# A change to a kernel

A Trainium2 kernel in Tile. Each change is traced through the code before it is run; then its result is given, and at the end why.

## The inputs

The reference program's inputs, by name, type and shape:

~~~text
x: float32 [8, 2048, 64]
adj: float32 [2048, 2048]
L0_gnn_H: float32 [2048, 64]
L0_gnn_W: float32 [64, 64]
L0_gnn_W_ind: float32 [64, 64]
L0_gnn_a_node: float32 [64]
L0_gnn_a_gn: float32 [64]
L0_gnn_a_ge: float32 [64]
L0_gnn_fcW: float32 [64, 128]
L0_gnn_fcb: float32 [128]
L0_gnn_av: float32 [128]
L1_gnn_W: float32 [64, 64]
L1_gnn_a: float32 [128, 1]
L2_gnn_intervention_value: float32 [1, 64]
L2_gnn_W1: float32 [64, 128]
L2_gnn_b1: float32 [64]
L2_gnn_W2: float32 [64, 64]
L2_gnn_b2: float32 [64]
L3_gnn_embedding: float32 [2048, 16]
L3_gnn_weight: float32 [16, 3, 64, 64]
L3_gnn_bias: float32 [16, 64]
~~~

## The kernel

This version passes the check below. Parts that the changes do not touch are left out, as marked.

~~~python
from contextlib import ExitStack
import concourse.bass as bass
import concourse.tile as tile
from concourse import mybir
from concourse._compat import with_exitstack
from concourse.masks import make_identity
FP = mybir.dt.float32
FR = mybir.dt.float32r
AF = mybir.ActivationFunctionType
OP = mybir.AluOpType
AX = mybir.AxisListType
PSUM = bass.MemoryType.PSUM
DRAM = bass.MemoryType.DRAM
P = 128
B, N, F = 8, 2048, 64
E = 64
NP = B // 2
NT = N // P
CW = 512
NCW = N // CW
NEG = -1e30
EPS = 1e-5
def half(b2):
    return slice(b2 * 64, (b2 + 1) * 64)
def cols(c, w=CW):
    return slice(c * w, (c + 1) * w)
# ... lines 27 to 32 left out
):
    nc = tc.nc
    mm = nc.tensor.matmul
    keep = ctx.enter_context(tc.tile_pool(name="keep", bufs=1))
    dram = ctx.enter_context(tc.tile_pool(name="dram", bufs=1, space=DRAM))
# ... lines 38 to 46 left out
    for b2 in range(2):
        nc.vector.memset(blk[half(b2), half(b2)], 1.0)
        nc.vector.memset(avg[half(b2), half(b2)], 1.0 / F)
    eps = keep.tile([P, 1], FP, name="eps")
# ... lines 51 to 53 left out
        for b2 in range(2):
            nc.sync.dma_start(out=c[half(b2), :], in_=src)
        return c
    def block_diag(pool, src, name):
        w = pool.tile([P, P], FP, name=name)
        nc.vector.memset(w, 0.0)
        for b2 in range(2):
            nc.sync.dma_start(out=w[half(b2), half(b2)], in_=src)
        return w
    def from_half(pool, col, name):
        ws = []
        for b2 in range(2):
# ... lines 66 to 70 left out
    def layer_norm_relu(dst, src, ps, sb, c, tags=("lnc", "lnq")):
        s = cols(c)
        mean = ps.tile([P, CW], FP, tag="ln", name="mean")
        mm(mean, avg, src[:, s], start=True, stop=True)
        xc = sb.tile([P, CW], FP, tag=tags[0], name="xc")
# ... lines 76 to 78 left out
        var = ps.tile([P, CW], FP, tag="ln", name="var")
        mm(var, avg, q, start=True, stop=True)
        nc.scalar.activation(q, var, AF.Sqrt, bias=eps)
# ... lines 82 to 84 left out
        tp = ps.tile([P, 4, P], FP, tag=tag, name="tp")
# ... lines 86 to 89 left out
    xs = ExitStack()
# ... lines 91 to 97 left out
    with ExitStack() as l0:
        w0 = l0.enter_context(tc.tile_pool(name="w0", bufs=1))
        W = block_diag(w0, t["L0_gnn_W"], "W")
        W_ind = block_diag(w0, t["L0_gnn_W_ind"], "W_ind")
# ... lines 102 to 116 left out
        for b2 in range(2):
# ... lines 118 to 141 left out
            Y = ypool.tile([P, NT, NP, P], FP, name="Y")
            with ExitStack() as s1:
                hp = s1.enter_context(tc.tile_pool(name="hn", bufs=2))
# ... lines 145 to 147 left out
                    hn = hp.tile([P, N], FP, tag="hn", name="hn")
# ... lines 149 to 153 left out
                        py = ps.tile([P, 4, P], FP, tag="yy", name="py", bufs=2)
# ... lines 155 to 163 left out
                deg = ps.tile([P, CW], FP, tag="deg", name="deg", bufs=2)
                for g in range(4):
                    at = sp.tile([P, 4, CW], FP, tag="at", name="at")
# ... lines 167 to 201 left out
                    pa = ps.tile([P, CW], FP, tag="ps", name="pa")
# ... lines 203 to 210 left out
                den = sb.tile([P, 1], FP, tag="den", name="den")
# ... lines 212 to 217 left out
                    transpose_tiles(ps, "ps", hT[p], hN, g, nc.scalar.copy)
                    transpose_tiles(ps, "ps", al, alT, g, nc.vector.tensor_copy)
# ... lines 220 to 228 left out
            pe = ps.tile([P, 256], FP, tag="ps", name="pe")
# ... lines 230 to 235 left out
            pf = ps.tile([P, 2, 256], FP, tag="ps", name="pf")
# ... lines 237 to 240 left out
            pse = ps.tile([P, 2, B, 32], FP, tag="ps", name="pse")
# ... lines 242 to 247 left out
                st = sb.tile([P, B], FP, tag="st", name="st", bufs=6)
# ... lines 249 to 252 left out
                st = sb.tile([P, B], FP, tag="st", name="st", bufs=6)
# ... lines 254 to 256 left out
                tp = ps.tile([P, NP, P], FP, tag="pc", name="tpc")
# ... lines 258 to 262 left out
        with ExitStack() as s0:
            HW = N // 2
# ... lines 265 to 304 left out
                    acc = ps.tile([P, HW], FP, tag="acc", name="acc")
# ... lines 306 to 341 left out
    with ExitStack() as l1:
        w1 = l1.enter_context(tc.tile_pool(name="w1", bufs=1))
        W = block_diag(w1, t["L1_gnn_W"], "W1")
        a_src = w1.tile([P, 2], FP, name="a_src")
        nc.vector.memset(a_src, 0.0)
        for b2 in range(2):
# ... lines 348 to 353 left out
        with ExitStack() as s0:
            hp = s0.enter_context(tc.tile_pool(name="hn1", bufs=2))
# ... lines 356 to 358 left out
                hn = hp.tile([P, N], FP, tag="hn", name="hn")
# ... lines 360 to 365 left out
                    transpose_tiles(ps, "tp", hT[p], hN[:, :, p, :], c, nc.vector.tensor_copy)
# ... lines 367 to 384 left out
                den = sb.tile([P, 1], FP, tag="den", name="den", bufs=4)
# ... lines 386 to 393 left out
                    tp = ps.tile([P, 2, 2, P], FP, tag="tp", name="tp")
# ... lines 395 to 455 left out
        sb = s0.enter_context(tc.tile_pool(name="b3_sb", bufs=1))
        ps = s0.enter_context(tc.tile_pool(name="b3_ps", bufs=2, space=PSUM))
# ... lines 458 to 467 left out
    sb = ctx.enter_context(tc.tile_pool(name="p_sb", bufs=2))
    ps = ctx.enter_context(tc.tile_pool(name="p_ps", bufs=2, space=PSUM))
    def spread(vN, c):
        pe = ps.tile([P, CW], FP, tag="ln", name="pe")
        for m in range(NT):
            mm(pe, vN[:, m, :], aT[m][:, cols(c)], start=m == 0, stop=m == NT - 1)
        return pe
    for p in range(NP):
# ... lines 476 to 483 left out
            transpose_tiles(ps, "tp", v, vN, c, nc.scalar.copy)
        for step in range(3):
# ... lines 486 to 492 left out
                ph = ps.tile([P, CW], FP, tag="tp", name="ph")
# ... lines 494 to 497 left out
                pv = ps.tile([P, CW], FP, tag="tp", name="pv")
# ... lines 499 to 505 left out
                    transpose_tiles(ps, "tp", v, vN2, c, nc.vector.tensor_copy)
# ... lines 507 to 512 left out
            transpose_tiles(ps, "tp", z, zN, c, nc.scalar.copy)
# ... lines 514 to 517 left out
            transpose_tiles(ps, "tp", y1, yN, c, nc.scalar.copy)
        for c in range(NCW):
# ... lines 520 to 523 left out
            for k in range(4):
                i = 4 * c + k
                ns = slice(i * P, (i + 1) * P)
                px = ps.tile([P, P], FP, tag="tp", name="px")
                nc.tensor.transpose(px, xp[:, ns], ident)
                for h in range(2):
# ... lines 530 to 537 left out
                    pr = sb.tile([P, D3, F], FP, tag="pr", name="pr")
# ... lines 539 to 547 left out
SLOTS, NB = 512, 4
HN = N // 2
LN_EXP = "natural_log_exp_and_others"
class InOrder:
    def __init__(self, tc, engine):
        self.tc, self.engine = tc, engine
    def __getattr__(self, name):
        def issue(*args, **kw):
            self.tc.keep_in_program_order(getattr(self.engine, name)(*args, **kw))
        return issue
class Kit:
    def __init__(self, tc, t, pool):
        nc = self.nc = tc.nc
        self.tc, self.t, self.strict = tc, t, False
# ... lines 562 to 566 left out
        nc.vector.memset(self.avg, 0.0)
        for b2 in range(2):
# ... lines 569 to 578 stand in the diff
        for k in ("b1", "b2c", "ivc", "b1c"):
            setattr(self, k, pool.tile([P, 1], FP, name=f"{k}_f"))
        self.bad = pool.tile([P, 7 + NT * NCW], FP, name="bad")
        nc.vector.memset(self.bad, 0.0)
    def adj_rows(self, m, s):
        return self.t["adjT"][m * P : (m + 1) * P, s].bitcast(FR)
    def column(self, pool, src, name):
        c = pool.tile([P, 1], FP, name=name)
# ... lines 587 to 594 stand in the diff
            self.nc.sync.dma_start(out=w[half(b2), half(b2)], in_=src)
# ... lines 596 to 610 stand in the diff
        nc, t, mm = self.nc, self.t, self.nc.tensor.matmul
# ... lines 612 to 632 stand in the diff
        one = self.nc.tensor.matmul(*args, **kw)
        if self.strict:
            self.tc.keep_in_program_order(one)
    def turn(self, dst, src):
        one = self.nc.tensor.transpose(dst, src, self.ident)
        if self.strict:
            self.tc.keep_in_program_order(one)
    def use_ln_exp(self):
        self.tc.keep_in_program_order(self.nc.scalar.preload_act_table_set(LN_EXP))
    def norm_steps(self, dst, src, mean, var, xc, q):
        nc, mm = self.nc, self.mm
# ... lines 644 to 649 left out
        for c in range(n):
            if callable(var):
                var = var()
            mm(var[:, cols(c)], self.avg, q[:, cols(c)], start=True, stop=True)
        nc.scalar.activation(q, var, AF.Ln, bias=self.eps)
        nc.scalar.activation(q, q, AF.Exp, scale=-0.5)
        nc.vector.scalar_tensor_tensor(dst, xc, 0.0, q, op0=OP.max, op1=OP.mult)
        yield
    def norm(self, *tiles):
        for _ in self.norm_steps(*tiles):
            pass
def layer0(kit, hn, x1_dram, open_early, late_tile, between):
    tc, nc, t = kit.tc, kit.nc, kit.t
    mm = nc.tensor.matmul
    ident, ones, bad = kit.ident, kit.ones, kit.bad
    ctx = ExitStack()
    w0 = ctx.enter_context(tc.tile_pool(name="v0", bufs=1, reuse_waits="tile"))
    dram = ctx.enter_context(tc.tile_pool(name="h_dram", bufs=1, space=DRAM))
# ... lines 668 to 677 left out
    lst = sP.enter_context(tc.tile_pool(name="list", bufs=1, reuse_waits="tile"))
    Q = lst.tile([P, NT, 2, E], FR, name="Q")
    slot = lst.tile([P, SLOTS], FP, name="slot")
    mid = lst.tile([P, NT], FP, name="mid")
    width = lst.tile([P, NT], FP, name="width")
# ... lines 683 to 686 left out
    def features(i):
        hi = lst.tile([P, B * F + 2 * B], FR, tag="hhi", name="hhi", bufs=3)
        lo = lst.tile([P, B * F + 2 * B], FR, tag="hlo", name="hlo", bufs=3)
        nc.gpsimd.dma_start(out=hi, in_=hi_dram[i].bitcast(FR))
        nc.gpsimd.dma_start(out=lo, in_=lo_dram[i].bitcast(FR))
        return hi, lo
    with ExitStack() as sA:
        ypool = sA.enter_context(tc.tile_pool(name="yf", bufs=1, reuse_waits="tile"))
        M = ypool.tile([P, NT, 2, E], FP, name="M")
        MT = ypool.tile([E, N], FP, name="MT")
        agg = ypool.tile([P, B, F], FP, name="agg")
        Wx = ypool.tile([P, P + 4], FP, name="W0x")
        a_ge = ypool.tile([P, F], FP, name="a_gef")
# ... lines 700 to 707 stand in the diff
                nc.sync.dma_start(out=a2[half(b2), b2 : b2 + 1], in_=t["L0_gnn_a_node"])
                nc.sync.dma_start(out=a2[half(b2), 2 + b2 : 3 + b2], in_=t["L0_gnn_a_gn"])
            nc.sync.dma_start(out=a_ge, in_=t["L0_gnn_a_ge"].rearrange("f o -> o f").to_broadcast([P, F]))
            nc.sync.dma_start(out=fcb, in_=t["L0_gnn_fcb"])
            nc.sync.dma_start(out=av, in_=t["L0_gnn_av"])
            for b2 in range(2):
# ... lines 714 to 798 stand in the diff
            for h in range(2):
                nc.vector.tensor_copy(ones_r[:, half(h)], ones)
            BF_ = B * F
            pg = ps.tile([P, B, F], FP, tag="pg", name="pg")
# ... lines 803 to 826 stand in the diff
                deg = ps.tile([P, CW], FP, tag="ph", name="deg", bufs=2)
                for k in range(2):
                    mm(deg, ones_r, ds[:, k, :], start=k == 0, stop=k == 1)
                rdeg = sb.tile([P, CW], FP, tag="rdeg", name="rdeg", bufs=1)
                nc.vector.tensor_reduce(bad[:, 3 + c : 4 + c], deg, AX.X, OP.min)
                nc.vector.tensor_scalar(bad[:, 3 + c : 4 + c], bad[:, 3 + c : 4 + c], 0.5, None, op0=OP.is_lt)
                nc.vector.tensor_scalar(rdeg, deg, 1.0, 2.0, op0=OP.max, op1=OP.mult)
# ... lines 834 to 837 left out
            def members(i):
                held = []
                def begin():
                    hi = sb.tile([P, BF_ + 2 * B], FR, tag="hi", name="hi")
                    lo = sb.tile([P, BF_ + 2 * B], FR, tag="lo", name="lo")
# ... lines 843 to 848 left out
                def part(j):
                    hi, lo, es, hs = held
                    ph = ps.tile([P, 2, P + 4], FP, tag="ph", name="ph", bufs=2)
# ... lines 852 to 899 left out
                pt = ps.tile([P, NP, E], FP, tag="ph", name="pt", bufs=2)
# ... lines 901 to 921 left out
                ps_e = ps.tile([P, B], FP, tag="ph", name="ps_e", bufs=2)
# ... lines 923 to 937 left out
            def rows(c):
                e = kept[f"e{c}"] = sb.tile([16, CW], FP, tag="ev", name="eT", bufs=4)
                nc.sync.dma_start(out=e, in_=t["embT"][:, cols(c)])
            def biases(c):
                e = kept[f"e{c}"]
                pb = ps.tile([P, 4, P], FP, tag="ph", name="pb", bufs=2)
                for k in range(4):
                    mm(pb[:, k, :], e[:, k * P : (k + 1) * P], bw, start=True, stop=True)
# ... lines 946 to 962 stand in the diff
        loaded = [features(i) for i in range(2)]
    load_early = open_early()
    gT = hn
    with ExitStack() as s0:
        hot = s0.enter_context(tc.tile_pool(name="s_hot", bufs=2, reuse_waits="tile"))
        sb = s0.enter_context(tc.tile_pool(name="s_sb", bufs=2, reuse_waits="tile"))
        ps = s0.enter_context(tc.tile_pool(name="s_ps", bufs=1, space=PSUM, reuse_waits="tile"))
        V, A, G = InOrder(tc, nc.vector), InOrder(tc, nc.scalar), InOrder(tc, nc.gpsimd)
        mm = kit.mm
        flat = lambda a: a.rearrange("p b f -> p (b f)")
        ident_r = sb.tile([P, P], FR, name="ident_r", bufs=1)
        nc.vector.tensor_copy(ident_r, ident)
        tiles = [{} for i in range(NT)]
        def nodes(i):
            d = tiles[i]
            d["sT"] = hot.tile([P, SLOTS], FR, tag="sT", name="sT", bufs=3)
            tmp = hot.tile([P, SLOTS], FP, tag="tmp", name="tmp", bufs=1)
            A.activation(tmp, slot, AF.Abs, bias=mid[:, i : i + 1])
            G.tensor_scalar(d["sT"], tmp, width[:, i : i + 1], None, op0=OP.is_lt)
        def ranks(i):
            d = tiles[i]
            d["px"] = ps.tile([P, SLOTS], FP, tag="px", name="px", bufs=2)
            mm(d["px"], Q[:, i].rearrange("p h e -> p (h e)"), d["sT"], start=True, stop=True)
# ... lines 986 to 989 left out
        def turn(i):
            d = tiles[i]
            d["pt"] = ps.tile([P, NB, P], FP, tag="px", name="pts", bufs=2)
            for k in range(NB):
                mm(d["pt"][:, k, :], d["sT"][:, k * P : (k + 1) * P], ident_r, start=True, stop=True)
        def turned(i):
            d = tiles[i]
            d["S"] = sb.tile([P, NB, P], FP, tag="S", name="S", bufs=3)
            A.activation(d["S"], d.pop("pt"), AF.Copy)
# ... lines 999 to 1009 left out
            d["be"] = sb.tile([P, NB, B], FP, tag="be", name="be")
            d["wt"] = sb.tile([P, NB, B], FP, tag="wt", name="wt")
# ... lines 1012 to 1014 left out
        held = {}
# ... lines 1016 to 1032 left out
                mix, tiles[i]["be"][:, k, :, None].to_broadcast([P, B, F]), 1.0, pd, op0=OP.add, op1=OP.mult
# ... lines 1034 to 1040 left out
            G.tensor_tensor(mix, ex, tiles[i]["wt"][:, k, :, None].to_broadcast([P, B, F]), op=OP.mult)
# ... lines 1042 to 1063 left out
        for step in (nodes, ranks, edges, turn, turned, shares, shared):
# ... lines 1065 to 1068 left out
        kit.strict = True
        last = NB * NT
# ... lines 1071 to 1110 left out
        kit.strict = False
    sP.close()
    one = between(None)
    V, A = InOrder(tc, nc.vector), InOrder(tc, nc.scalar)
    mm = kit.mm
    with ExitStack() as s0:
        io = s0.enter_context(tc.tile_pool(name="o_io", bufs=9, reuse_waits="tile"))
        sb = s0.enter_context(tc.tile_pool(name="o_sb", bufs=2, reuse_waits="tile"))
        ps = s0.enter_context(tc.tile_pool(name="o_ps", bufs=2, space=PSUM, reuse_waits="tile"))
        chunks = [(p, c) for p in range(NP) for c in range(NCW)]
        ivs, ths, tgs, ccs, xs = {}, {}, {}, {}, []
# ... lines 1122 to 1161 left out
        kit.strict = False
        first(1)
        for c in range(NCW):
            xs.append(sb.tile([P, CW], FP, tag="x", name="xo", bufs=NCW))
# ... lines 1166 to 1168 left out
        for i in range(len(chunks) + 2):
# ... lines 1170 to 1183 left out
            if i in (1, 4, 8):
                p = 1 + i // 4
                nc.gpsimd.dma_start(out=x1_dram[p], in_=gT[p], accum_op=OP.add)
        for _ in steps:
            pass
    ctx.close()
class Layer1:
    def __init__(self, kit, x1_dram):
        tc, nc, t = kit.tc, kit.nc, kit.t
        self.kit, self.x1_dram = kit, x1_dram
        self.turn = 0
# ... lines 1195 to 1200 stand in the diff
        self.lasting = ExitStack()
        self.ps = l1.enter_context(tc.tile_pool(name="l1_ps", bufs=1, space=PSUM, reuse_waits="tile"))
    def neighbour_steps(self, p):
        kit, sb, ps, Wx = self.kit, self.sb, self.ps, self.kit.W1x
        nc, mm = kit.nc, kit.mm
        x1_dram, r_dram = self.x1_dram, self.r_dram
        keep = self.sb2
        sc = sb.tile([P, NT, 4], FP, tag="sc", name="sc", bufs=1)
        vd = keep.tile([P, NT, 2], FP, tag="vd", name="vd")
        wd = keep.tile([P, NT, 2], FP, tag="wd", name="wd")
        hS = None
        for c in range(NCW):
            x = sb.tile([P, CW], FP, tag="x", name="x1", bufs=1)
            nc.sync.dma_start(out=x, in_=x1_dram[p, :, cols(c)])
            mean = ps.tile([P, CW], FP, tag="ln", name="mean")
            var = ps.tile([P, CW], FP, tag="ln", name="var")
            xc = sb.tile([P, CW], FP, tag="xc", name="xc")
            q = sb.tile([P, CW], FP, tag="q", name="q", bufs=1)
            hn = xc
# ... lines 1220 to 1223 left out
            for g in range(2):
# ... lines 1225 to 1227 left out
                ph = ps.tile([P, 2, P + 4], FP, tag="h", name="ph")
# ... lines 1229 to 1242 left out
        pr = ps.tile([2 * NT, P], FP, tag="h", name="pr")
# ... lines 1244 to 1248 left out
    def first_neighbours(self, xs, V, A):
        kit, sb, ps = self.kit, self.sb, self.ps
        nc, mm = kit.nc, kit.mm
        sc = sb.tile([P, NT, 4], FP, tag="sc", name="sc", bufs=1)
        vd = sb.tile([P, NT, 2], FP, tag="vd", name="vd", bufs=1)
        wd = sb.tile([P, NT, 2], FP, tag="wd", name="wd", bufs=1)
# ... lines 1255 to 1257 left out
            xc = [sb.tile([P, CW], FP, tag="xc", name="xc") for k in range(2)]
            mean = [ps.tile([P, CW], FP, tag=g, name="mean") for g in ("ln", "h")]
# ... lines 1260 to 1268 left out
            var = [ps.tile([P, CW], FP, tag=g, name="var") for g in ("ln", "h")]
# ... lines 1270 to 1307 left out
        self.first = [self.scores(0, 0, None) for b2 in range(2)]
        for b2, r in enumerate(self.first):
# ... lines 1310 to 1316 left out
        pr = ps.tile([2 * NT, P], FP, tag="h", name="pr")
        kit.turn(pr, rs.rearrange("p b t -> p (b t)"))
        rr = sb.tile([2 * NT, P], FP, tag="rr", name="rr", bufs=1)
        V.tensor_copy(rr, pr)
        nc.sync.dma_start(out=self.r_dram[0].rearrange("b (t n) -> (b t) n", n=P), in_=rr)
        self.now = hS, vd, wd
        yield
    def scores(self, p, hf, b2):
        self.turn += 1
        r = (self.sb2 if self.turn % 3 == 0 else self.R).tile([P, HN], FP, tag="R", name="R", bufs=2 - (self.turn % 3 == 0))
        if b2 is None:
            return r
        one = self.kit.nc.sync.dma_start(
            out=r, in_=self.r_dram[p, b2 : b2 + 1, cols(hf, HN)].to_broadcast([P, HN])
        )
        if p == NP - 1:
# ... lines 1333 to 1339 stand in the diff
        self.first = None
        o = ps.tile([P, HN], FP, tag="o", name="o")
# ... lines 1342 to 1346 left out
        def sums(m, pts):
            for k in range(2):
                for b2 in range(2):
                    q = 32 * (2 * k + b2)
                    mm(
                        dn[q : q + 32, :], vd[:, m, b2 : b2 + 1].to_broadcast([P, 32]), pts[b2][:, cols(k)],
                        start=m == 0, stop=m == NT - 1, tile_position=(0, q),
                    )
        for m in range(NT):
            pts = []
            for b2 in range(2):
                pt = self.pt.tile([P, HN], FP, tag="pt", name="pt")
                nc.vector.scalar_tensor_tensor(
                    pt, R[b2], wd[:, m, b2 : b2 + 1], aT[m][:, s].bitcast(FP), op0=OP.max, op1=OP.mult
                )
                pts.append(pt)
            order = (features, sums)[:: -1 if m % 2 else 1]
            order[0](m, pts)
            between(m)
# ... lines 1366 to 1379 stand in the diff
            nc.scalar.activation(e, r, AF.Relu, scale=-1.0)
# ... lines 1381 to 1387 stand in the diff
        self.pt = self.lasting.enter_context(tc.tile_pool(name="att_pt", bufs=6, reuse_waits="tile"))
        self.sb2 = sb = l1.enter_context(tc.tile_pool(name="att_sb", bufs=2, reuse_waits="tile"))
        self.ps2 = l1.enter_context(tc.tile_pool(name="att_ps", bufs=2, space=PSUM, reuse_waits="tile"))
        kit.use_ln_exp()
        kit.strict = True
        ends, now = [], self.now
        for p in range(NP):
            last = p == NP - 1
            if last:
                self.near.close()
                self.R = l1.enter_context(tc.tile_pool(name="l1_late", bufs=2, reuse_waits="tile"))
            steps = following(self.ps, self.pt, self.lasting) if last else self.neighbour_steps(p + 1)
# ... lines 1400 to 1415 left out
class Weave:
# ... lines 1417 to 1420 left out
    def step(self, c):
        d = next(c[1], None)
        if d is None:
            self.chains.remove(c)
        else:
            c[0] = self.now + d
# ... lines 1427 to 1437 left out
class Layers23:
    def __init__(self, kit, x2_dram, x3_dram, out, part, ctx):
# ... lines 1440 to 1442 left out
        self.fin = self.ctx.enter_context(kit.tc.tile_pool(name="f_in", bufs=2, side="right", reuse_waits="tile"))
# ... lines 1444 to 1485 left out
def layers23(self, aT):
# ... lines 1487 to 1494 left out
    w2 = ctx.enter_context(tc.tile_pool(name="w2f", bufs=1, reuse_waits="tile"))
    sb = ctx.enter_context(tc.tile_pool(name="f_sb", bufs=2, reuse_waits="tile"))
    ps = ctx.enter_context(tc.tile_pool(name="f_ps", bufs=2, space=PSUM, reuse_waits="tile"))
# ... lines 1498 to 1517 left out
    LENT = (None, None, ("fold", 2), ("pr", 3))
# ... lines 1519 to 1533 left out
    def turned(v, c, lent=None):
        tp = ps.tile([P, 4, P], FP, tag="tp", name="tp")
        for k in range(4):
            m = 4 * c + k
            kit.turn(tp[:, k, :], v[:, m * P : (m + 1) * P])
        hi, lo = parts(lent)
        nc.scalar.copy(hi, tp)
        nc.vector.tensor_tensor(lo, tp, hi.bitcast(FP), op=OP.subtract)
        return hi, lo
# ... lines 1543 to 1555 left out
    def spread(acc, y, c, start, ms):
        for m in ms:
            weave.until(lambda: y[m // 4] is not None)
            for h, part in enumerate(y[m // 4]):
                mm(acc, part[:, m % 4, :], aT[m][:, cols(c)], start=start, stop=m == NT - 1 and h == 1)
                start = False
            weave.passed(0.47)
    def load(dst, src, c):
        nc.sync.dma_start(out=dst, in_=src[:, cols(c)])
        return dst
# ... lines 1566 to 1618 left out
    def weights(step):
        if step == 1:
            for h in range(2):
                nc.sync.dma_start(out=W3[half(h)], in_=t["L3_gnn_weight"])
            nc.sync.dma_start(out=emb, in_=t["L3_gnn_embedding"].rearrange("(t p) d -> p t d", p=P))
            return
        nc.vector.tensor_sub(W3[:, 0, :], W3[:, 0, :], W3[:, 2, :])
        nc.vector.tensor_scalar(W3[:, 2, :], W3[:, 2, :], 2.0, None, op0=OP.mult)
# ... lines 1627 to 1717 left out
):
# ... lines 1719 to 1721 left out
    with ExitStack() as s:
        keep = s.enter_context(tc.tile_pool(name="keep_f", bufs=1))
        dram = s.enter_context(tc.tile_pool(name="x_dram", bufs=1, space=DRAM))
# ... lines 1725 to 1727 left out
        low = s.enter_context(tc.tile_pool(name="hn_f", bufs=1, reuse_waits="tile"))
        hn = [low.tile([P, N], FP, tag=f"hn{p}", name=f"hn{p}") for p in range(NP)]
        aT, ahead = [None] * NT, []
        def load(m, a):
            nc.gpsimd.dma_start(out=a, in_=kit.adj_rows(m, slice(0, N)))
            aT[m] = a
        def early():
            high = s.enter_context(tc.tile_pool(name="adj_f", bufs=1, side="right", reuse_waits="tile"))
            return lambda m: m < NT - NP and load(m, high.tile([P, N], FR, name=f"aT{m}"))
        def late_tile(p):
            load(NT - NP + p, low.tile([P, N], FR, tag=f"hn{p}", name=f"aTl{p}"))
# ... lines 1739 to 1748 left out
        ps = s.enter_context(tc.tile_pool(name="flag_ps", bufs=1, space=PSUM))
        nc.vector.tensor_reduce(kit.bad[:, 0:1], kit.bad, AX.X, OP.add)
        pb = ps.tile([F, 1], FP, name="pbad")
        nc.tensor.matmul(pb, kit.ones, kit.bad[:, 0:1], start=True, stop=True)
        nc.vector.tensor_scalar(flag, pb[0:1, :], 0.5, None, op0=OP.is_lt)
    with tc.If(nc.values_load(flag[0:1, 0:1]) < 1):
        general(tc, t, out)
def layout(inputs):
    import numpy as np
# ... lines 1758 to 1763 stand in the diff
        "L1_gnn_WT": a["L1_gnn_W"].T,
        "HT": a["L0_gnn_H"].T,
        "embT": a["L3_gnn_embedding"].T,
        "L2_gnn_W1T": a["L2_gnn_W1"].T,
        "L2_gnn_W2": a["L2_gnn_W2"],
        "L2_gnn_W2T": a["L2_gnn_W2"].T,
        "L2_gnn_intervention_value": a["L2_gnn_intervention_value"].reshape(F, 1),
        "L3_gnn_weight": a["L3_gnn_weight"].transpose(2, 1, 0, 3).reshape(F, 3, 16 * F),
    }
    for k in ("L0_gnn_H", "L0_gnn_W", "L0_gnn_W_ind", "L0_gnn_fcW", "L1_gnn_W", "L1_gnn_a", "L3_gnn_embedding", "L3_gnn_bias"):
# ... lines 1774 to 1790 left out
~~~

## The check

Each version is built for the chip and then run in the instruction-level simulator with its race detector on. The run must end, and the outputs must be finite and agree with the reference within bounds. A version can fail by a data race, a semaphore race, a deadlock, NaN or inf, wrong values, a read of memory that it has not written, or a refusal by the build. The simulator fills memory that was never written with NaN and refuses most reads of bytes that still belong to an earlier tile. Tile gives a tile its slot at its first write; tiles of one tag take their slots in the order in which the code first writes them, while other ready work may be reordered; a deadlock over slots is found when the kernel is built.

## Change 1, to the kernel above

~~~diff
--- before.py
+++ after.py
@@ -569,10 +569,6 @@
             nc.vector.memset(self.avg[half(b2), half(b2)], 1.0 / F)
         self.eps = pool.tile([P, 1], FP, name="eps_f")
         nc.vector.memset(self.eps, EPS)
-        self.wide = pool.tile([P, P], FP, name="wide")
-        nc.vector.memset(self.wide, 0.0)
-        for q in range(4):
-            nc.vector.memset(self.wide[32 * q : 32 * q + 32, half(q % 2)], 1.0 / 32)
         self.W1x = pool.tile([P, P + 4], FP, name="W1x")
         for k in ("W1v", "W1e", "W2", "Wvc", "Wec", "cb"):
             setattr(self, k, pool.tile([P, P], FP, name=f"{k}_f"))
@@ -587,8 +583,9 @@
         for b2 in range(2):
             self.nc.sync.dma_start(out=c[half(b2), :], in_=src)
         return c
-    def block_diag(self, pool, src, name):
-        return self.block_diag_in(pool.tile([P, P], FP, name=name), src)
+    def block_diag(self, pool, src, name, tag=None):
+        kw = dict(tag=tag, bufs=1) if tag else {}
+        return self.block_diag_in(pool.tile([P, P], FP, name=name, **kw), src)
     def block_diag_in(self, w, src):
         self.nc.vector.memset(w, 0.0)
         for b2 in range(2):
@@ -596,15 +593,15 @@
         return w
     def layer1_weights(self, pool, ps):
         nc, t = self.nc, self.t
-        W = self.block_diag(pool, t["L1_gnn_W"], "W1f")
-        WT = self.block_diag(pool, t["L1_gnn_WT"], "W1Tf")
+        W = self.block_diag(pool, t["L1_gnn_W"], "W1f", "wd")
+        WT = self.block_diag(pool, t["L1_gnn_WT"], "W1Tf", "wt")
         a4 = pool.tile([P, 4], FP, name="a4")
         nc.vector.memset(a4, 0.0)
         for b2 in range(2):
             nc.sync.dma_start(out=a4[half(b2), b2 : b2 + 1], in_=t["L1_gnn_a"][F : 2 * F, :])
             nc.sync.dma_start(out=a4[half(b2), 2 + b2 : 3 + b2], in_=t["L1_gnn_a"][0:F, :])
         nc.vector.tensor_copy(self.W1x[:, 0:P], W)
-        pw = ps.tile([P, 4], FP, tag="yy", name="pw1")
+        pw = ps.tile([P, 4], FP, tag="ph", name="pw1", bufs=2)
         nc.tensor.matmul(pw, WT, a4, start=True, stop=True)
         nc.vector.tensor_copy(self.W1x[:, P : P + 4], pw)
     def layer2_weights(self, pool, ps):
@@ -612,21 +609,21 @@
         self.block_diag_in(self.W1v, t["L2_gnn_W1T"][0:F, :])
         self.block_diag_in(self.W1e, t["L2_gnn_W1T"][F : 2 * F, :])
         self.block_diag_in(self.W2, t["L2_gnn_W2T"])
-        W2n = self.block_diag(pool, t["L2_gnn_W2"], "W2n")
+        W2n = self.block_diag(pool, t["L2_gnn_W2"], "W2n", "wd")
         for dst, src in ((self.b1, "b1"), (self.b2c, "b2"), (self.ivc, "intervention_value")):
             for b2 in range(2):
                 nc.sync.dma_start(out=dst[half(b2), :], in_=t[f"L2_gnn_{src}"])
         for dst, w in ((self.Wvc, self.W1v), (self.Wec, self.W1e)):
-            pw = ps.tile([P, P], FP, tag="yy", name="pw2")
+            pw = ps.tile([P, P], FP, tag="ph", name="pw2", bufs=2)
             mm(pw, W2n, w, start=True, stop=True)
             nc.vector.tensor_copy(dst, pw)
-        pw = ps.tile([P, 1], FP, tag="yy", name="pwc")
+        pw = ps.tile([P, 1], FP, tag="ph", name="pwc", bufs=2)
         mm(pw, self.W1v, self.b2c, start=True, stop=True)
         nc.vector.tensor_add(self.b1c, pw, self.b1)
-        r = pool.tile([P, P], FP, name="b2r")
+        r = pool.tile([P, P], FP, tag="wt", name="b2r", bufs=1)
         for h in range(2):
             nc.vector.tensor_scalar(r[:, half(h)], self.ones, self.b2c, None, op0=OP.mult)
-        pw = ps.tile([P, P], FP, tag="yy", name="pwb")
+        pw = ps.tile([P, P], FP, tag="ph", name="pwb", bufs=2)
         mm(pw, r, self.W1e, start=True, stop=True)
         nc.vector.tensor_copy(self.cb, pw)
     def mm(self, *args, **kw):
@@ -700,8 +697,8 @@
         W_ind = kit.block_diag(ypool, t["L0_gnn_W_ind"], "W_indf")
         Y = [ypool.tile([P, NT, NP, P], FR, name=f"Y{k}") for k in range(2)]
         def weights(pool, ps):
-            W = kit.block_diag(pool, t["L0_gnn_W"], "W0f")
-            WT = kit.block_diag(pool, t["L0_gnn_WT"], "W0Tf")
+            W = kit.block_diag(pool, t["L0_gnn_W"], "W0f", "wd")
+            WT = kit.block_diag(pool, t["L0_gnn_WT"], "W0Tf", "wt")
             a2 = pool.tile([P, 4], FP, name="a2")
             nc.vector.memset(a2, 0.0)
             for b2 in range(2):
@@ -714,85 +711,145 @@
                 nc.sync.dma_start(out=fcW[half(b2), :], in_=t["L0_gnn_fcW"])
             nc.vector.tensor_scalar(Av, ones, av, None, op0=OP.mult)
             nc.vector.tensor_copy(Wx[:, 0:P], W)
-            pw = ps.tile([P, 4], FP, tag="yy", name="pw")
+            pw = ps.tile([P, 4], FP, tag="ph", name="pw", bufs=2)
             mm(pw, WT, a2, start=True, stop=True)
             nc.vector.tensor_copy(Wx[:, P : P + 4], pw)
-        def pairs(pool, ps):
-            tmp = pool.tile([P, SLOTS], mybir.dt.int32, name="iota_i")
-            nc.gpsimd.iota(tmp, pattern=[[1, SLOTS]], base=0, channel_multiplier=0)
-            nc.vector.tensor_copy(slot, tmp)
-            tri = pool.tile([P, P], FP, name="tri")
-            nc.gpsimd.iota(tmp[:, 0:P], pattern=[[1, P]], base=0, channel_multiplier=-1)
-            nc.vector.tensor_copy(tri, tmp[:, 0:P])
-            nc.vector.tensor_scalar(tri, tri, 0.0, None, op0=OP.is_ge)
+        def listing(ps):
+            held = {}
+            def slots():
+                tmp = lst.tile([P, SLOTS], mybir.dt.int32, tag="hhi", name="iota_i", bufs=3)
+                nc.gpsimd.iota(tmp, pattern=[[1, SLOTS]], base=0, channel_multiplier=0)
+                nc.vector.tensor_copy(slot, tmp)
+                tri = held["tri"] = lst.tile([P, P], FP, tag="hlo", name="tri", bufs=3)
+                ti = lst.tile([P, P], mybir.dt.int32, tag="hlo", name="iota_t", bufs=3)
+                nc.gpsimd.iota(ti, pattern=[[1, P]], base=0, channel_multiplier=-1)
+                nc.vector.tensor_copy(tri, ti)
+                nc.vector.tensor_scalar(tri, tri, 0.0, None, op0=OP.is_ge)
+                small = held["small"] = lst.tile([P, 5, NT], FP, tag="hlo", name="small", bufs=3)
+                held["rank"] = []
+            def ranks(g):
+                pr = ps.tile([P, 8, E], FP, tag="ph", name="pr", bufs=2)
+                for k in range(8):
+                    i = 8 * g + k
+                    mm(pr[:, k, :], MT[:, i * P : (i + 1) * P], held["tri"][0:E, 0:E], start=True, stop=True)
+                rank = lst.tile([P, 8, E], FP, tag="hhi", name="rank", bufs=3)
+                held["rank"].append(rank)
+                nc.vector.tensor_copy(rank, pr)
+                nc.vector.tensor_copy(held["small"][:, 0, 8 * g : 8 * g + 8], rank[:, :, E - 1])
+            def firsts():
+                deg, first, past = (held["small"][:, k] for k in range(3))
+                pc = ps.tile([P, NT], FP, tag="ph", name="pc", bufs=2)
+                mm(pc, held["tri"], deg, start=True, stop=True)
+                nc.vector.tensor_copy(past, pc)
+                nc.vector.tensor_sub(first, past, deg)
+            def numbers(g):
+                first = held["small"][:, 1, 8 * g : 8 * g + 8]
+                rank, gs = held["rank"][g], slice(8 * g, 8 * g + 8)
+                nc.vector.tensor_tensor(rank, rank, first[:, :, None].to_broadcast([P, 8, E]), op=OP.add)
+                nc.vector.tensor_tensor(rank, rank, M[:, gs, 0, :], op=OP.mult)
+                for h in range(2):
+                    nc.vector.tensor_scalar(Q[:, gs, h, :], rank, -1.0, None, op0=OP.add)
+            def widths():
+                deg, first, past, lo = (held["small"][:, k] for k in range(4))
+                nc.vector.tensor_tensor(mid, first, past, op=OP.add)
+                nc.vector.tensor_scalar(mid, mid, -0.5, 0.5, op0=OP.mult, op1=OP.add)
+                nc.vector.tensor_scalar(width, deg, 0.5, None, op0=OP.mult)
+                nc.vector.tensor_reduce(bad[:, 0:1], deg, AX.X, OP.min)
+                nc.vector.tensor_scalar(bad[:, 0:1], bad[:, 0:1], 0.5, None, op0=OP.is_lt)
+                nc.vector.tensor_scalar(lo, past, SLOTS + 0.5, None, op0=OP.is_gt)
+                nc.vector.tensor_reduce(bad[:, 1:2], lo, AX.X, OP.max)
+                nc.vector.tensor_reduce(bad[0:E, 2:3], MT, AX.X, OP.max)
+                nc.vector.tensor_scalar(bad[0:E, 2:3], bad[0:E, 2:3], 0.5, None, op0=OP.is_lt)
+            return [slots, lambda: ranks(0), lambda: ranks(1), firsts, lambda: numbers(0), lambda: numbers(1), widths]
+        sp = sA.enter_context(tc.tile_pool(name="streamf", bufs=6, reuse_waits="tile"))
+        dsp = sA.enter_context(tc.tile_pool(name="degrees", bufs=2, reuse_waits="tile"))
+        aps = sA.enter_context(tc.tile_pool(name="a_ps", bufs=1, space=PSUM, reuse_waits="tile"))
+        accs = lambda: [aps.tile([P, CW], FP, tag=f"acc{p}", name=f"acc{p}") for p in range(NP)]
+        def rows_of(c, g):
+            at = sp.tile([P, 2, CW], FR, tag="at", name="at")
+            nc.gpsimd.dma_start(
+                out=at,
+                in_=t["adjT"][g * 2 * P : (g + 1) * 2 * P, cols(c)].bitcast(FR).rearrange("(k p) n -> p k n", p=P),
+            )
+            return at
+        with ExitStack() as s1:
+            sb = s1.enter_context(tc.tile_pool(name="nf_sb", bufs=2, reuse_waits="tile"))
+            ps = s1.enter_context(tc.tile_pool(name="nf_ps", bufs=2, space=PSUM, reuse_waits="tile"))
+            V, A, G = InOrder(tc, nc.vector), InOrder(tc, nc.scalar), InOrder(tc, nc.gpsimd)
+            acc, ds = accs(), dsp.tile([P, 2, CW], FR, tag="ds", name="ds")
+            groups = lambda a: a.rearrange("p (g f) -> p g f", f=F)
+            spans = lambda a: a[:, :, None].to_broadcast([P, B, F])
+            xs, xc, st, tp, py, at = {}, {}, {}, {}, {}, {}
+            def load(i):
+                xs[i] = sb.tile([P, B * F], FP, tag="x", name="x", bufs=5)
+                nc.sync.dma_start(out=xs[i], in_=t["xN"][i * P : (i + 1) * P, :])
+            def sums(i):
+                st[i] = sb.tile([P, 2, B], FP, tag="st", name="st", bufs=4)
+                V.tensor_reduce(st[i][:, 0], groups(xs[i]), AX.X, OP.add)
+                V.tensor_scalar(st[i][:, 0], st[i][:, 0], -1.0 / F, None, op0=OP.mult)
+            def centred(i):
+                xc[i] = sb.tile([P, B * F], FP, tag="xc", name="xc", bufs=4)
+                G.tensor_tensor(groups(xc[i]), groups(xs[i]), spans(st[i][:, 0]), op=OP.add)
+            def squares(i):
+                A.activation(xs[i], xc[i], AF.Square)
+            def sums2(i):
+                V.tensor_reduce(st[i][:, 1], groups(xs.pop(i)), AX.X, OP.add)
+            def scales(i):
+                A.activation(st[i][:, 1], st[i][:, 1], AF.Ln, bias=kit.eps, scale=1.0 / F)
+                A.activation(st[i][:, 1], st[i][:, 1], AF.Exp, scale=-0.5)
+            def scaled(i):
+                V.scalar_tensor_tensor(
+                    groups(xc[i]), groups(xc[i]), 0.0, spans(st.pop(i)[:, 1]), op0=OP.max, op1=OP.mult
+                )
+            def turns(i):
+                tp[i] = ps.tile([P, NP, P], FP, tag="tp", name="tpx")
+                x = xc.pop(i)
+                for p in range(NP):
+                    kit.turn(tp[i][:, p, :], x[:, p * P : (p + 1) * P])
+            def turned(i):
+                d = tp.pop(i)
+                for p in range(NP):
+                    A.activation(hn[p][:, i * P : (i + 1) * P], d[:, p, :], AF.Copy)
+            def maps(i):
+                py[i] = ps.tile([P, NP, P], FP, tag="yy", name="py")
+                for p in range(NP):
+                    kit.mm(py[i][:, p, :], hn[p][:, i * P : (i + 1) * P], W_ind, start=True, stop=True)
+            def halves(i):
+                A.activation(Y[0][:, i], py[i], AF.Copy)
+                V.tensor_tensor(Y[1][:, i], py.pop(i), Y[0][:, i].bitcast(FP), op=OP.subtract)
+            def spread(m):
+                for p in range(NP):
+                    for h in range(2):
+                        kit.mm(acc[p], Y[h][:, m, p, :], at[m // 2][:, m % 2, :], start=m + h == 0, stop=m == NT - 1 and h == 1)
+            def degrees(g):
+                if g:
+                    G.tensor_tensor(ds, (at[0] if g == 1 else ds).bitcast(FP), at[g].bitcast(FP), op=OP.add)
+            kit.use_ln_exp()
+            for i in range(4):
+                load(i)
+            for g in range(6):
+                at[g] = rows_of(0, g)
             for h in range(2):
                 nc.sync.dma_start(out=M[:, :, h, :], in_=t["L0_gnn_H"].rearrange("(t p) e -> p t e", p=P))
-            Mf = M.rearrange("p t h e -> p (t h e)")
-            nc.vector.tensor_scalar(Mf, Mf, 0.0, None, op0=OP.is_gt)
             nc.sync.dma_start(out=MT, in_=t["HT"])
-            nc.vector.tensor_scalar(MT, MT, 0.0, None, op0=OP.is_gt)
-            rank = pool.tile([P, NT, E], FP, name="rank")
-            deg = pool.tile([P, NT], FP, name="deg")
-            first = pool.tile([P, NT], FP, name="first")
-            past = pool.tile([P, NT], FP, name="past")
-            for g in range(2):
-                pr = ps.tile([P, 8, E], FP, tag="yy", name="pr")
-                for k in range(8):
-                    i = 8 * g + k
-                    mm(pr[:, k, :], MT[:, i * P : (i + 1) * P], tri[0:E, 0:E], start=True, stop=True)
-                nc.vector.tensor_copy(rank[:, 8 * g : 8 * g + 8, :], pr)
-            nc.vector.tensor_copy(deg, rank[:, :, E - 1])
-            pc = ps.tile([P, NT], FP, tag="yy", name="pc")
-            mm(pc, tri, deg, start=True, stop=True)
-            nc.vector.tensor_copy(past, pc)
-            nc.vector.tensor_sub(first, past, deg)
-            nc.vector.tensor_tensor(rank, rank, first[:, :, None].to_broadcast([P, NT, E]), op=OP.add)
-            nc.vector.tensor_tensor(rank, rank, M[:, :, 0, :], op=OP.mult)
-            for h in range(2):
-                nc.vector.tensor_scalar(Q[:, :, h, :], rank, -1.0, None, op0=OP.add)
-            nc.vector.tensor_tensor(mid, first, past, op=OP.add)
-            nc.vector.tensor_scalar(mid, mid, -0.5, 0.5, op0=OP.mult, op1=OP.add)
-            nc.vector.tensor_scalar(width, deg, 0.5, None, op0=OP.mult)
-            lo = pool.tile([P, NT], FP, name="bad_t")
-            nc.vector.tensor_reduce(bad[:, 0:1], deg, AX.X, OP.min)
-            nc.vector.tensor_scalar(bad[:, 0:1], bad[:, 0:1], 0.5, None, op0=OP.is_lt)
-            nc.vector.tensor_scalar(lo, past, SLOTS + 0.5, None, op0=OP.is_gt)
-            nc.vector.tensor_reduce(bad[:, 1:2], lo, AX.X, OP.max)
-            nc.vector.tensor_reduce(bad[0:E, 2:3], MT, AX.X, OP.max)
-            nc.vector.tensor_scalar(bad[0:E, 2:3], bad[0:E, 2:3], 0.5, None, op0=OP.is_lt)
+            kit.strict = True
+            for j in range(NT + 5):
+                on = lambda k: 0 <= j - k < NT
+                if 0 < j and j + 3 < NT:
+                    load(j + 3)
+                for lag, step in (
+                    (0, sums), (0, centred), (1, squares), (1, sums2), (2, turns), (3, maps),
+                    (4, halves), (1, scales), (1, scaled), (2, turned), (5, spread),
+                ):
+                    if on(lag):
+                        step(j - lag)
+                m = j - 5
+                if m > 0 and m % 2:
+                    degrees(m // 2)
+                    if 1 <= m // 2 and m // 2 + 5 < NT // 2:
+                        at[m // 2 + 5] = rows_of(0, m // 2 + 5)
+            kit.strict = False
         with ExitStack() as s1:
-            pool = s1.enter_context(tc.tile_pool(name="rank", bufs=1, reuse_waits="tile"))
-            sb = s1.enter_context(tc.tile_pool(name="nf_sb", bufs=2, reuse_waits="tile"))
-            ps = s1.enter_context(tc.tile_pool(name="nf_ps", bufs=2, space=PSUM, reuse_waits="tile"))
-            kit.use_ln_exp()
-            for p in range(NP):
-                for hf in range(2):
-                    s = cols(hf, HN)
-                    x = sb.tile([P, HN], FP, tag="x", name="x", bufs=3)
-                    for k in range(2):
-                        nc.sync.dma_start(out=x[:, cols(k)], in_=t["xT"][p, :, cols(2 * hf + k)])
-                    mean = ps.tile([P, HN], FP, tag="mean", name="mean", bufs=1)
-                    var = ps.tile([P, HN], FP, tag="var", name="var")
-                    xc = sb.tile([P, HN], FP, tag="xc", name="xc")
-                    q = sb.tile([P, HN], FP, tag="q", name="q")
-                    kit.norm(hn[p][:, s], x, mean, var, xc, q)
-                    for c in (2 * hf, 2 * hf + 1):
-                        py = ps.tile([P, 4, P], FP, tag="yy", name="py")
-                        for k in range(4):
-                            m = 4 * c + k
-                            mm(py[:, k, :], hn[p][:, m * P : (m + 1) * P], W_ind, start=True, stop=True)
-                        yh = Y[0][:, 4 * c : 4 * c + 4, p, :]
-                        nc.scalar.copy(yh, py)
-                        nc.vector.tensor_tensor(Y[1][:, 4 * c : 4 * c + 4, p, :], py, yh.bitcast(FP), op=OP.subtract)
-                if p == 0:
-                    pairs(pool, ps)
-                if p == 1:
-                    weights(pool, ps)
-                    kit.layer1_weights(pool, ps)
-                if p == 2:
-                    kit.layer2_weights(pool, ps)
-        with ExitStack() as s1:
-            sp = s1.enter_context(tc.tile_pool(name="streamf", bufs=6, reuse_waits="tile"))
             sb = s1.enter_context(tc.tile_pool(name="e_sb", bufs=2, reuse_waits="tile"))
             ps = s1.enter_context(tc.tile_pool(name="e_ps", bufs=1, space=PSUM, reuse_waits="tile"))
             ones_r = sb.tile([P, P], FR, name="ones_r", bufs=1)
@@ -803,24 +860,22 @@
             pd = ps.tile([P, B], FP, tag="pd", name="pd")
             units = []
             def industry(c):
-                acc = [ps.tile([P, CW], FP, tag=f"acc{p}", name=f"acc{p}") for p in range(NP)]
-                ds = sb.tile([P, 2, CW], FR, tag="ds", name="ds")
+                acc, ds = accs(), dsp.tile([P, 2, CW], FR, tag="ds", name="ds")
                 for g in range(NT // 2):
-                    at = sp.tile([P, 2, CW], FR, tag="at", name="at")
-                    nc.gpsimd.dma_start(
-                        out=at,
-                        in_=t["adjT"][g * 2 * P : (g + 1) * 2 * P, cols(c)].bitcast(FR).rearrange("(k p) n -> p k n", p=P),
-                    )
+                    at = rows_of(c, g)
                     for k in range(2):
                         m = 2 * g + k
                         for p in range(NP):
                             for h in range(2):
                                 mm(acc[p], Y[h][:, m, p, :], at[:, k, :], start=m + h == 0, stop=m == NT - 1 and h == 1)
-                        if units:
-                            units.pop(0)()
+                        for _ in range(2 - k):
+                            if units:
+                                units.pop(0)()
                     if g > 0:
                         nc.vector.tensor_tensor(ds, (was if g == 1 else ds).bitcast(FP), at.bitcast(FP), op=OP.add)
                     was = at
+                out_of(c, acc, ds)
+            def out_of(c, acc, ds):
                 ev = [sb.tile([P, CW], FP, tag="ev", name="ev", bufs=4) for p in range(NP)]
                 for p in range(NP):
                     (nc.scalar.copy if p % 2 else nc.vector.tensor_copy)(ev[p], acc[p])
@@ -946,17 +1001,29 @@
                 bs = sb.tile([P, CW], FP, tag="ev", name="bs", bufs=4)
                 nc.scalar.copy(bs, pb.rearrange("p k n -> p (k n)"))
                 nc.sync.dma_start(out=kit.bias_dram[:, cols(c)], in_=bs)
-            last = None
+            def marks():
+                Mf = M.rearrange("p t h e -> p (t h e)")
+                nc.vector.tensor_scalar(Mf, Mf, 0.0, None, op0=OP.is_gt)
+                nc.vector.tensor_scalar(MT, MT, 0.0, None, op0=OP.is_gt)
+            small = s1.enter_context(tc.tile_pool(name="small_w", bufs=1, reuse_waits="tile"))
+            weights(small, ps)
+            marks()
+            last, rest = None, listing(ps)
+            rest += [lambda: kit.layer1_weights(small, ps), lambda: kit.layer2_weights(small, ps)]
             for i in range(NT):
                 begin_, part_, end_ = members(i)
                 units += [begin_, part_] + ([last] if last else [])
+                if i % 2 and rest:
+                    units.append(rest.pop(0))
                 last = end_
+            units += rest
             units += [last, table_1]
             units += [lambda: rows(0), lambda: None, table_2, lambda: rows(1)]
             for c, step in enumerate((table_3, table_4, table_5)):
                 units += [lambda c=c: biases(c), step] + ([lambda c=c: rows(c + 2)] if c < 2 else [])
             units += [lambda: biases(3)]
-            for c in range(NCW):
+            out_of(0, acc, ds)
+            for c in range(1, NCW):
                 industry(c)
             while units:
                 units.pop(0)()
@@ -1195,6 +1262,7 @@
         self.l1 = l1 = ExitStack()
         dram = l1.enter_context(tc.tile_pool(name="r_dram", bufs=1, space=DRAM))
         self.r_dram = dram.tile([NP, 2, N], FP, name="r_dram")
+        self.d_dram = dram.tile([2, 4, CW], FP, name="d_dram")
         self.near = near = ExitStack()
         self.R = near.enter_context(tc.tile_pool(name="l1_R", bufs=2, side="right", reuse_waits="tile"))
         self.sb = near.enter_context(tc.tile_pool(name="l1_sb", bufs=2, side="right", reuse_waits="tile"))
@@ -1333,7 +1401,7 @@
             self.kit.tc.keep_in_program_order(one)
         return r
     def attend(self, aT, p, hS, vd, wd, hf, between):
-        kit, sb, ps, wide = self.kit, self.sb2, self.ps2, self.kit.wide
+        kit, sb, ps = self.kit, self.sb2, self.ps2
         nc, mm = kit.nc, kit.mm
         s = cols(hf, HN)
         R = self.first or [self.scores(p, hf, b2) for b2 in range(2)]
@@ -1366,14 +1434,17 @@
             order[1](m, pts)
         ds = sb.tile([P, CW], FP, tag="res", name="ds", bufs=1)
         nc.vector.tensor_scalar_max(ds, dn, 1e-30)
+        nc.scalar.activation(ds, ds, AF.Ln)
+        nc.scalar.activation(ds, ds, AF.Exp, scale=-1.0)
+        rows = self.d_dram[hf]
+        nc.gpsimd.dma_start(out=rows, in_=ds.rearrange("(q r) n -> q r n", r=32)[:, 0, :])
         den = sb.tile([P, HN], FP, tag="den", name="den", bufs=1)
-        def total(k):
-            pr = ps.tile([P, CW], FP, tag="r", name="prd", bufs=1)
-            mm(pr, wide[half(k), :], ds[half(k), :], start=True, stop=True)
-            nc.scalar.activation(den[:, cols(k)], pr, AF.Ln)
+        for b2 in range(2):
+            nc.gpsimd.dma_start(
+                out=den[half(b2), :].rearrange("p (k n) -> p k n", k=2),
+                in_=rows.rearrange("(k b) n -> b k n", b=2)[b2 : b2 + 1].to_broadcast([F, 2, CW]),
+            )
         def end():
-            total(1)
-            nc.scalar.activation(den, den, AF.Exp, scale=-1.0)
             r = sb.tile([P, HN], FP, tag="res", name="res", bufs=1)
             nc.vector.tensor_mul(r, o, den)
             e = sb.tile([P, HN], FP, tag="den", name="e", bufs=1)
@@ -1381,7 +1452,7 @@
             nc.scalar.activation(e, e, AF.Exp, scale=-1.0)
             nc.vector.scalar_tensor_tensor(e, e, -1.0, r, op0=OP.add, op1=OP.max)
             nc.gpsimd.dma_start(out=self.x1_dram[p, :, s], in_=e, accum_op=OP.add)
-        return [lambda: total(0), end]
+        return [lambda: None, lambda: None, end]
     def run(self, aT, following):
         kit, l1 = self.kit, self.l1
         tc, nc = kit.tc, kit.nc
@@ -1758,6 +1829,7 @@
     a = {k: np.asarray(v) for k, v in inputs.items()}
     g = {
         "xT": a["x"].transpose(0, 2, 1).reshape(NP, P, N),
+        "xN": a["x"].transpose(1, 0, 2).reshape(N, B * F),
         "adj": a["adj"],
         "adjT": a["adj"].T,
         "L0_gnn_WT": a["L0_gnn_W"].T,
~~~

### Trace

1. The hunks in order.
- `wide` and its memsets are removed; `block_diag` gains `tag`, `bufs=1`.
- The weight routines share SBUF tags "wd" and "wt"; PSUM tag "yy" becomes "ph", `bufs=2`.
- `pairs` becomes `listing`, with tiles in `lst` tags "hhi" and "hlo" (`bufs=3`). Pools `sp`, `dsp`, `aps` open in `sA`. A pipelined norm over `xN` feeds `hn`, `Y`, `acc`, `ds` for chunk 0.
- `industry` takes `accs()` and `rows_of`, pops 2 then 1 units, and ends in `out_of`.
- `marks`, pool `small`, the `rest` units, `out_of(0, acc, ds)`, `range(1, NCW)`.
- `d_dram` [2, 4, 512]; `attend` sends reciprocal rows through DRAM into `den`; three closures are returned.
- `layout` gains "xN" [2048, 512].

2. PSUM banks, 8 of 2 KiB per partition as the Trainium skill, "PSUM — Partial Sum Buffer", states. `aps`: 4 tags of 512 fp32, 4 banks. `nf_ps`: "tp" [P, 4, 128] is 2048 B, twice; "yy" likewise, twice. The sum is 8. `e_ps`: pg 1, pd 1, ph 2, plus `aps` 4, also 8. `pr` [P, 8, 64] is 2048 B, one bank. Both phases fit exactly.

3. Pipeline data order. For tile i: `sums`, `centred` at j=i; `squares`, `sums2`, `scales`, `scaled` at i+1; `turns`, `turned` at i+2; `maps` i+3; `halves` i+4; `spread` i+5. Within a trip the list puts `squares` before `sums2` before `scales` before `scaled`, and `turns` before `turned`. `spread(15)` runs at j=20, the last of `range(21)`. `xN` columns p·128 to p·128+127 hold batches 2p and 2p+1, so the transpose gives the partition layout of "xT". Each reader follows its writer.

4. Pipeline slots.
- "x", 5 slots: loads 0 to 3 first, `load(j + 3)` for j=1 to 12 gives 4 to 15. x5 (j=2) takes the slot of x0, last read by `sums2(0)` at j=1.
- "xc", 4: xc[4] at j=4, xc[0] freed by `turns(0)` at j=2.
- "yy", 2: `maps(2)` at j=5 reuses py[0], read by `halves(0)` at j=4.
- "at", 6: m=3 (j=8) runs `degrees(1)`, the last reader of at[0], then loads at[6]; m=5 loads at[7] after `degrees(2)`; m=7 fails `8 < 8`. All 8 groups load, and `ds` sums at[0] to at[7] by m=15.
No wait points forward in program order.

5. Tags "wd" and "wt", one slot each. W0f is last read by `tensor_copy(Wx[:, 0:P], W)`, W1f by its own copy, before W2n is written; `r` follows W1Tf's matmul. The units run in that order, so each slot is free in time.

6. Tags "hhi" and "hlo". "hlo" holds `tri`, `ti`, `small`: 3 of 3. Can the iota into `ti`, written before `tri` though declared after it, block? Three slots are free, so both get one. "hhi" holds `tmp` and two `rank` tiles: 3 of 3. `features(0)` and `features(1)` come after the unit list drains, when `widths` has read `small`. `small[:, 0]` columns 0 to 7 and 8 to 15 are written before `firsts`; rows 1, 2, 3 are written before use and row 4 is never read. `marks()` thresholds `MT` ahead of `ranks(0)`.

7. Unit order. `rest` has 9 entries; odd i pops 8, ending with `layer1_weights`; `units += rest` adds `layer2_weights`. Each printed "ph" tile is written and read inside one unit. The bodies of `part` and `end_` are left out, so whether they hold a "ph" slot across units is not shown.

8. `den` values. `sums` writes `dn` at q = 32·(2k + b2), so quadrant 2k+b2 holds batch b2, column half k. `rows` viewed `(k b) n -> b k n` at b2 gives rows b2 and 2+b2, written to `den[half(b2)]` columns k·512. The Ln and Exp(−1) give 1/max(dn, 1e-30), at most 1e30, finite. The intended mapping equals the removed `wide` matmul. The store and the loads touch one DRAM pool tile, so Tile draws the read-after-write wait, and the next write of `d_dram[hf]` waits on those loads. `r` takes the single "res" slot after the store has read `ds`.

9. The source pattern `ds.rearrange("(q r) n -> q r n", r=32)[:, 0, :]`. With a row of 512 elements the view is [[32·512, 4], [512, 32], [1, 512]]; the index 0 drops the middle dim and leaves [[32·512, 4], [1, 512]]. Is this a legal SBUF operand? The Trainium skill, "DMA: Bandwidth & Descriptors", warns that the descriptor generator takes the partition from dim 0 alone and mis-addresses when a later dim steps partitions. Here the only partition step lies in dim 0, and the later dim stays inside the row, covering partitions 0, 32, 64, 96, all written by `tensor_scalar_max(ds, dn, 1e-30)`. The one-row rule for dim 0 is stated for compute engines; on a 32-row step in a DMA the Trainium skill does not say. This stays an open build risk, with no fault shown.

10. The broadcast load repeats its source with step 0 over 64 partitions and names each `den` element once, which the same DMA page allows. Both sides are fp32 and the queue is GpSimd.

11. New GpSimd compute. `centred` reads `xs`, `st` and writes `xc`; `degrees` reads `at`, `ds`: all SBUF, none PSUM. `degrees` writes the float32r tile `ds` from fp32 views; whether GpSimd may produce float32r, the Trainium skill does not say. `G.tensor_scalar(d["sT"], ...)` in `nodes` shows a float32r output from that engine building, though for another instruction.

12. SBUF growth. The norm phase now holds `sp` 6×4 KiB = 24, `dsp` 2×4 = 8, x 10, xc 8: about 50 KiB, against the old x 12, xc 8, q 8, `rank` pool about 10: 38 KiB. The second phase gains `small`, about 1.1 KiB, and loses 0.5 KiB of `wide`. "hhi" and "hlo" keep their 2112 B slot, since 2048 B tiles fit. The total cannot be formed, as `e_sb` and `lst` are partly left out.

13. The returned list grows from two closures to three. Its consumer in `run` is left out. If `end` now runs later, `o` is held longer, which bears on slots that the printed lines do not show.

14. Weighing. No printed line gives a race, a slot cycle or an unwritten read. The open risks are a build refusal of the strided pattern or of space, then the unseen consumer of the closures. The riskiest new access is the store from `ds`, closed by `[:, 0, :]`, which leaves the partition step in dim 0 over fully written rows. The version is expected to pass.

Verdict before the run: it passes the check (chance of passing: 60 in 100).

### Result

The version passed the check. It also gave the right result on a Trainium2 chip.

## Why change 1 passed

A near version deadlocked:

~~~text
DeadlockException: Deadlock detected!
Tile W1Tf_1811 (needed by I-1812, InstMemset from kernel.py::590) is waiting for a slot of tag 'wt' of pool 'small_w' (bufs=1); all of that tag's slots are held by W0Tf_785.
Tile at_347 (needed by I-348, InstDMACopy from kernel.py::770) is waiting for a slot of tag 'at' (without tag= or offset=, a tile's tag is its name) of pool 'streamf' (bufs=6); all of that tag's slots are held by at_168, at_170, at_172, at_174, at_176, at_178.
Tile aTl0_3988 (needed by I-3989, InstDMACopy from kernel.py::1803) is waiting for a slot of tag 'hn0' of pool 'hn_f' (bufs=1); all of that tag's slots are held by hn0_96.
[cut]
~~~

From that version to this one:

~~~diff
--- before.py
+++ after.py
@@ -847,6 +847,6 @@
                 if m > 0 and m % 2:
                     degrees(m // 2)
-                    if m // 2 + 6 < NT // 2:
-                        at[m // 2 + 6] = rows_of(0, m // 2 + 6)
+                    if 1 <= m // 2 and m // 2 + 5 < NT // 2:
+                        at[m // 2 + 5] = rows_of(0, m // 2 + 5)
             kit.strict = False
         with ExitStack() as s1:
~~~

The tightest place is the refill of tag "at" in pool `streamf`, `bufs=6`. Six tiles load ahead, `at[0]` to `at[5]`. `degrees(0)` does nothing because of `if g:`, so the last reader of `at[0]` is `degrees(1)`, at m=3.

The near version tested `m // 2 + 6 < NT // 2` and so issued `at[6]` at m=1. That load needs the slot of `at[0]`, which only the later `degrees(1)` frees. Both are GpSimd instructions, and `degrees` goes through `InOrder`; the load likely stands ahead of it in order, which closes the cycle. The message names the waiter, `at_347` with all six slots held by `at_168` to `at_178`, but not the instruction that should free one. The waits on 'wt' and 'hn0' are likely downstream, as both lie later in the program.

The line `if 1 <= m // 2 and m // 2 + 5 < NT // 2` loads `at[6]` at m=3, just after `degrees(1)`. At that point `at[0]` and `at[1]` are released; `at[7]` follows at m=5. The message shows only that the tile waits while all slots of its tag are held; that a slot is freed once all accesses of its holder are done is how Tile releases tiles, and the reader order comes from the code. The chip run confirms the result, including the DMA from every 32nd partition of `ds`.

The trace in hindsight. Step 4 decided it: it named `degrees(1)` as last reader of `at[0]` and placed the load of `at[6]` after it. The last step ranked the strided store from `ds` as the riskiest access, while the near version broke on "at".

The build and the chip run settle the doubts of step 9 (32-row step in dim 0), step 11 (float32r output of `degrees` on GpSimd) and step 12 (space). Steps 7 and 13 rested on left-out lines, as did the contents of "hhi", "hlo" and `e_ps` in steps 2 and 6; the pass shows no slot cycle there.

To carry over. When a load refills a tag whose slots are all held and the readers are kept in program order on the load's engine, find the last reader of the tile whose slot it is to take, including a delayed one such as a running sum whose first step reads two tiles, and check that the load is written after it.
